# A change to a kernel

A Trainium2 kernel in raw Bass. Each change is traced through the code before it is run; then its result is given, and at the end why.

## The inputs

From the reference program:

~~~python
kernel_name = 'mk_gnn_preln_d2_gnn_r32_5f8c25'
~~~

The reference program's inputs, by name, type and shape:

~~~text
x: float32 [50000, 256]
src: int32 [75000]
dst: int32 [75000]
L0_gnn_W: float32 [3, 256, 256]
L0_gnn_al: float32 [3, 8, 32]
L0_gnn_ar: float32 [3, 8, 32]
L0_gnn_b: float32 [3, 256]
L1_gnn_Wq: float32 [256, 256]
L1_gnn_bq: float32 [256]
L1_gnn_Wk: float32 [256, 256]
L1_gnn_bk: float32 [256]
L1_gnn_Wv: float32 [256, 256]
L1_gnn_bv: float32 [256]
L1_gnn_Wo: float32 [256, 256]
L1_gnn_bo: float32 [256]
~~~

## The kernel

This version passes the check below. Parts that the changes do not touch are left out, as marked.

~~~python
import concourse.bass as bass
from concourse import mybir
from contextlib import ExitStack
F32 = mybir.dt.float32
BF16 = mybir.dt.bfloat16
F16 = mybir.dt.float16
I32 = mybir.dt.int32
ALU = mybir.AluOpType
ACT = mybir.ActivationFunctionType
AX = mybir.AxisListType
N = 50000
E = 75000
F = 256
HEADS = 8
HD = F // HEADS
P = 128
BATCH = 7
NBK = 392
NBATCH = NBK // BATCH
ROW = F + HEADS
T = 588
# ... lines 22 to 24 left out
    def __init__(self, eng, sem, per=0, turn=0, base=0):
        self.eng, self.sem, self.per, self.k = eng, sem, per, 0
# ... lines 27 to 35 left out
class Scope:
# ... lines 37 to 39 left out
    def sb(self, name, shape, dt=F32):
        return self.ctx.enter_context(self.nc.sbuf_tensor(f"{self.tag}_{name}", shape, dt))
    def ps(self, name, shape, dt=F32):
        return self.ctx.enter_context(self.nc.psum_tensor(f"{self.tag}_{name}", shape, dt))
    def sem(self, name):
        self.sems.append(self.ctx.enter_context(self.nc.semaphore(f"{self.tag}_{name}")))
        return self.sems[-1]
# ... lines 47 to 50 left out
                def _(sp):
                    for sem in self.sems:
                        sp.sem_clear(sem)
# ... lines 54 to 57 left out
        block = ctx.enter_context(nc.Block())
        @block.gpsimd
        def _(pool):
            pool.memset(k.ones[:], 1.0).then_inc(filled, 1)
            pool.iota(k.iota_f[:], pattern=[[1, P]], base=0, channel_multiplier=0,
                      allow_small_or_imprecise_dtypes=True).then_inc(filled, 1)
            pool.wait_ge(filled, 2)
            pool.affine_select(out=k.ident[:], in_=k.ones[:], compare_op=ALU.is_equal, fill=0.0,
                               base=0, pattern=[[1, P]], channel_multiplier=-1).then_inc(filled, 1)
            pool.affine_select(out=k.tri_f[:], in_=k.ones[:], compare_op=ALU.is_gt, fill=0.0,
                               base=0, pattern=[[1, P]], channel_multiplier=-1).then_inc(filled, 1)
        @block.vector
        def _(dve):
            dve.wait_ge(filled, 4)
            dve.tensor_copy(k.ones_b[:], k.ones[:]).then_inc(cast, 1)
            dve.wait_ge(cast, 1)
class Constants:
    def __init__(self, s):
        self.pool_dma = [s.sem(f"pool_dma{i}") for i in range(4)]
        self.pool_count = [0] * 4
# ... lines 78 to 82 left out
        self.ones_b = s.sb("ones_b", [P, P], BF16)
NP = NBK * P
# ... lines 85 to 97 left out
        self.last = s.sb(f"last{tag}", [P, NBK])
# ... lines 99 to 108 left out
class Beside:
    def __init__(self, one):
        self.one, self.n, self.due, self.pace = one, 0, 0.0, 0.0
    def more(self, n):
        for _ in range(min(n, NBK - self.n)):
# ... lines 114 to 122 left out
RP = 4
def sort_and_project(nc, k, src, dst, graphs, x, table):
    W = HALO + T
    NG = 2
    BC = 4
    NT = 4 * P + 1
    with ExitStack() as ctx:
# ... lines 130 to 134 left out
        place = s.sb("place", [P, T])
# ... lines 136 to 140 left out
        rows = s.sb("rows", [P, 1])
# ... lines 142 to 154 left out
        before = s.sb("before", [P, NG * 2, NT], BF16)
# ... lines 156 to 169 left out
        xin = s.sb("xin", [P, RP, BATCH, F])
# ... lines 171 to 179 left out
        stats_ready, variances, roots, inverted, scaled, hid, hid_turned, hid_copied, multiplied, taken = (s.sem(n) for n in (
            "stats_ready", "variances", "roots", "inverted", "scaled", "hid", "hid_turned", "hid_copied", "multiplied",
            "taken"))
        x_loaded = [s.sem(f"x_loaded{i}") for i in range(RP)]
        table_stored = [s.sem(f"table_stored{i}") for i in range(2)]
# ... lines 185 to 195 stand in the diff
        @block.sync
        def _(sp):
            sp.wait_ge(cleared, 2)
# ... lines 199 to 208 left out
            def store(a):
                sp.wait_ge(taken, (a.i + 1) * BATCH + 1)
                sp.dma_start(table[bass.ds(a.i * (BATCH * P), BATCH * P), :].rearrange("(b p) f -> p b f", p=P),
                             rows_out[:, a.q]).then_inc(table_stored[a.q], 16)
            def first():
                for h in range(RP):
                    load(Batch(0, h, ring=RP))
            def batch(a, after):
                if after >= RP:
                    load(a.plus(RP))
                store(a)
            turns = NBATCH // RP
# ... lines 221 to 229 left out
            for q in range(2):
                sp.wait_ge(table_stored[q], 16 * (NBATCH // 2))
        @block.gpsimd
        def _(pool):
# ... lines 234 to 245 left out
            pool.memset(both[:], 0.0).then_inc(counted, 1)
            pool.wait_ge(counted, 10)
            pool.wait_ge(sorted_, 1)
# ... lines 249 to 255 stand in the diff
                for i in range(BC):
                    for r in range(2):
                        c = g * BC + i
# ... lines 259 to 271 stand in the diff
                i, b = n // BATCH, n % BATCH
                if b == 0:
                    dve.wait_ge(scaled, i + 1)
                dve.wait_ge(hid_turned, n)
                dve.tensor_scalar(hidden[:, n % RP, :], xin[:, i % RP, b, :], rstd[:, i % RP, b:b + 1], move[:, i % RP, b:b + 1],
                                  ALU.mult, ALU.add).then_inc(hid, 1)
            def statistics(n):
                i, b = n // BATCH, n % BATCH
                if b == 0:
                    dve.wait_ge(x_loaded[i % RP], (i // RP + 1) * 32)
                dve.bn_stats(stats[:, i % RP, b, :], xin[:, i % RP, b, :]).then_inc(stats_ready, 1)
            def variance(i):
                dve.wait_ge(stats_ready, (i + 1) * BATCH + i)
                dve.sem_inc(passed, 1)
# ... lines 286 to 541 left out
        def _(act):
# ... lines 543 to 557 left out
            def first():
                for h in range(2):
                    root(Batch(0, h, ring=RP))
                act.sem_inc(hid_copied, RP - 1)
                rectify(Batch(0, 0, ring=RP), 0)
                act.sem_inc(taken, 1)
            def batch(a, after):
                for b in range(BATCH):
                    ahead(rectify, a, b, 1, after)
                    take(a, b)
                if after >= 2:
                    root(a.plus(2))
# ... lines 570 to 640 left out
def load_weights(nc, k, W, al, ar, b, w_o, b_o):
    L = 3
    with ExitStack() as ctx:
# ... lines 644 to 649 left out
        loaded, chain, moved = s.sem("loaded"), s.sem("chain"), s.sem("moved")
        split = s.sem("split")
        block = ctx.enter_context(nc.Block())
        @block.sync
        def _(sp):
# ... lines 655 to 661 left out
            sp.dma_start(k.b2_row[:], b[2:3].to_broadcast([P, F])).then_inc(loaded, 16)
            sp.dma_start(k.w_o[:], w_o.rearrange("(c p) n -> p c n", p=P)).then_inc(loaded, 16)
            sp.dma_start(rest[:], b_o.rearrange("(o n) -> o n", o=1)).then_inc(loaded, 16)
# ... lines 665 to 671 left out
        def _(dve):
# ... lines 673 to 684 left out
            for j, r in enumerate((rest[:], rest2[:])):
                for i in range(3):
                    ch.link(dve.tensor_copy(part[:, j, i, :], r))
# ... lines 688 to 694 stand in the diff
        block = ctx.enter_context(nc.Block())
        @block.sync
# ... lines 697 to 703 stand in the diff
        v = x[bass.ds(i * (BATCH * P), BATCH * P), :].rearrange("(b p) f -> p b f", p=P)
        sp.dma_start(to[:, 0:a, :], v[:, 0:a, :]).then_inc(loaded, 16)
        sp.dma_start(to[:, a:BATCH, :], v[:, a:BATCH, :]).then_inc(loaded, 16)
    else:
        n0 = (NBATCH - 1) * BATCH * P
        sp.dma_start(to[:, 0:a, :], x[n0:n0 + a * P, :].rearrange("(b p) f -> p b f", p=P)).then_inc(loaded, 16)
        sp.dma_start(to[0:TAIL_REST, a, :], x[n0 + a * P:N, :]).then_inc(loaded, 16)
RG = 4
# ... lines 712 to 714 left out
TURNS = 4
class Batch:
    def __init__(self, turn, h, i=None, ring=RG, size=BATCH):
        self.turn, self.h, self.ring, self.size = turn, h, ring, size
        self.i = turn * ring + h if i is None else i
        self.s, self.q, self.round = h % ring, h % 2, turn + h // ring
        self.pairs = turn * (ring // 2) + h // 2
    def plus(self, d):
        return Batch(self.turn, self.h + d, self.i + d, self.ring, self.size)
    def n(self, b):
        return self.i * self.size + b, (self.h * self.size + b) % 2
def ahead(one, a, b, d, after):
    if b + d < a.size:
        if after >= 0:
            one(a, b + d)
    elif after >= 1:
        one(a.plus(1), b + d - a.size)
def over_batches(eng, first, batch, batches=NBATCH, ring=RG, size=BATCH):
    first()
    looped = batches // ring - 1
    with eng.Fori(0, looped) as turn, eng.register() as number:
        for h in range(ring):
            eng.reg_mov(number, turn * ring + h)
            i = eng.snap(number, min_val=0, max_val=looped * ring - 1)
            batch(Batch(turn, h, i, ring, size), ring)
    left = batches - looped * ring
    for h in range(left):
        batch(Batch(looped, h, ring=ring, size=size), left - 1 - h)
class EdgeSoftmax:
    STEPS = 9
    def __init__(self, nc, k, s, graph, scale):
# ... lines 746 to 760 left out
        self.passed = s.sem("soft_passed")
        self.walled = [s.sem(f"walled{i}") for i in range(RG)]
# ... lines 763 to 827 left out
        last = self.graph.last[:, bass.ds(a.i * BATCH, BATCH)]
        return dve.tensor_tensor(to, self.share[:].rearrange("p (b h) -> p b h", h=HEADS),
                                 last.unsqueeze(2).to_broadcast([P, BATCH, HEADS]), ALU.subtract)
class OneHot:
    def __init__(self, nc, k, s, graph):
        self.nc, self.k, self.graph = nc, k, graph
        self.rows = s.sb("onehot", [P, RG, BATCH, P])
# ... lines 835 to 850 left out
    def copy(self, act, a, g):
        act.wait_ge(self.turned, a.i * 2 + (g + 1))
        n = G0 if g == 0 else BATCH - G0
        self.nc.scalar.copy(self.cols[:, g, 0:n, :].rearrange("p b n -> p (b n)"),
                            self.p_turn[:, 0:n * P]).then_inc(self.copied, 1)
def gat_layer(nc, k, graph, table_in, layer, table_out):
    with ExitStack() as ctx:
        s = Scope(nc, ctx, f"gat{layer}")
        rows = k.rows[:].rearrange("p (s b j c) -> p s b j c", s=RG, b=BATCH, j=2)
        place = s.sb("place", [P, RG, BATCH], I32)
        logit = s.sb("logit", [P, 2, BH])
        mean = s.sb("mean", [P, 2, F])
        mean_t = s.sb("mean_t", [P, TURNS, 2, P])
        out_rows = s.sb("out_rows", [P, 2, BATCH, ROW])
# ... lines 865 to 869 left out
        p_next = [s.ps(f"p_next{i}", [P, 512]) for i in range(2)]
# ... lines 871 to 874 left out
        gathered, before = k.pool_dma[0:RG], k.pool_count[0:RG]
        loaded = [s.sem(f"loaded{i}") for i in range(RG)]
        stored = [s.sem(f"stored{i}") for i in range(2)]
        block = ctx.enter_context(nc.Block())
        turns = NBATCH // RG
        def ring(a, b):
            return (a.h * BATCH + b) % TURNS
        each_er = p_er[:, 0:BATCH * 2 * HEADS].rearrange("p (b c) -> p b c", c=2 * HEADS)
        @block.gpsimd
        def _(pool):
            def gather(a):
                pool.wait_ge(placed, a.i + 1)
                for b in range(BATCH):
                    pool.wait_ge(averaged, a.n(b)[0] + 1)
                    pool.sem_inc(passed, 1)
                    pool.indirect_dma_start(rows[:, a.s, b, 0, :], None, table_in,
                                            bass.IndirectOffsetOnAxis(place[:, a.s, b:b + 1], 0),
                                            bounds_check=N - 1, oob_is_err=False).then_inc(gathered[a.s], 16)
# ... lines 893 to 907 left out
            def first():
                for h in range(RG):
                    soft.load_walls(sp, Batch(0, h))
                for h in range(RG):
                    sp.wait_ge(averaged, (h + 1) * BATCH)
                    load_own(Batch(0, h))
            def batch(a, after):
                if after >= RG:
                    sp.wait_ge(averaged, (a.i + 1) * BATCH + AHEAD)
                    load_own(a.plus(RG))
                    soft.load_walls(sp, a.plus(RG))
                store(a)
# ... lines 920 to 1111 left out
            def finish(a, b):
                n, q = a.n(b)
                act.wait_ge(product, n + TURNS)
                if b == 0:
                    act.wait_ge(stored[a.q], a.pairs * 16)
                nc.scalar.copy(out_rows[:, a.q, b, :], p_next[q][:, 0:ROW])
                nc.scalar.copy(k.er[:, bass.ds(n * (2 * HEADS), 2 * HEADS)], p_next[q][:, ROW:WCOLS]).then_inc(row_done, 1)
# ... lines 1119 to 1145 left out
def last_gat_layer(nc, k, graph, table_in, x, x_out):
    with ExitStack() as ctx:
        s = Scope(nc, ctx, "gat2")
        rows = k.rows[:].rearrange("p (s b j c) -> p s b j c", s=RG, b=BATCH, j=2)
        place = s.sb("place", [P, RG, BATCH], I32)
        logit = s.sb("logit", [P, 2, BH])
        x_rows = s.sb("x_rows", [P, RG, BATCH, F])
# ... lines 1153 to 1160 left out
        gathered, before = k.pool_dma[0:RG], k.pool_count[0:RG]
        loaded = [s.sem(f"loaded{i}") for i in range(RG)]
        x_loaded = [s.sem(f"x_loaded{i}") for i in range(RG)]
        stored = [s.sem(f"stored{i}") for i in range(RG)]
        block = ctx.enter_context(nc.Block())
        turns = NBATCH // RG
# ... lines 1167 to 1171 left out
            def gather(a):
                pool.wait_ge(placed, a.i + 1)
                for b in range(BATCH):
                    pool.wait_ge(averaged, a.n(b)[0] + 1)
                    pool.sem_inc(passed, 1)
                    pool.indirect_dma_start(rows[:, a.s, b, 0, :], None, table_in,
                                            bass.IndirectOffsetOnAxis(place[:, a.s, b:b + 1], 0),
                                            bounds_check=N - 1, oob_is_err=False).then_inc(gathered[a.s], 16)
# ... lines 1180 to 1185 left out
        def _(sp):
# ... lines 1187 to 1197 left out
            def first():
                for h in range(RG):
                    soft.load_walls(sp, Batch(0, h))
                for h in range(RG):
                    load_own(Batch(0, h))
                for h in range(2):
                    load_x(Batch(0, h))
            def batch(a, after):
                if after >= 2:
                    load_x(a.plus(2), after == 2)
                store(a)
                if after >= RG:
                    load_own(a.plus(RG))
                    soft.load_walls(sp, a.plus(RG))
# ... lines 1212 to 1215 left out
        def _(dve):
# ... lines 1217 to 1249 left out
            def first():
# ... lines 1251 to 1274 left out
            def batch(a, after):
# ... lines 1276 to 1311 left out
        def _(pe):
# ... lines 1313 to 1320 left out
            def add_up(a, b):
                n, _ = a.n(b)
                pe.wait_ge(messages, n + 1)
                pe.wait_ge(averaged, n + (AHEAD + 1 - SUMS))
                nc.tensor.matmul(sums(a, b)[:, 0:ROW], hot.rows[:, a.s, b, :], rows[:, a.s, b, 0, :],
                                 start=True, stop=False, skip_group_check=True)
                if b == 0:
                    pe.wait_ge(x_loaded[a.s], (a.round + 1) * 32)
# ... lines 1329 to 1332 left out
            def first():
# ... lines 1334 to 1346 left out
            def batch(a, after):
# ... lines 1348 to 1362 left out
        def _(act):
# ... lines 1364 to 1367 left out
            def first():
                a, then = Batch(0, 0), Batch(0, 1)
                for g in range(2):
                    hot.copy(act, a, g)
                copy_own(a)
                for g in range(2):
                    hot.copy(act, then, g)
                soft.exponentiate(act, a)
                copy_own(then)
                soft.exponentiate(act, then)
            def batch(a, after):
                for b in range(BATCH):
                    if b == 0 and after >= 2:
                        hot.copy(act, a.plus(2), 0)
                    if b == 1 and after >= 2:
                        hot.copy(act, a.plus(2), 1)
                    if b == 2 and after >= 2:
                        copy_own(a.plus(2))
# ... lines 1386 to 1392 stand in the diff
    with ExitStack() as ctx:
        s = Scope(nc, ctx, tag)
        xin = s.sb("xin", [P, RP, BATCH, F])
# ... lines 1396 to 1400 left out
        hidden_t = s.sb("hidden_t", [P, RP, 2, P])
        rows = [s.sb(f"rows{m}", [P, 2, BATCH, part[1]]) for m, part in enumerate(parts)]
# ... lines 1403 to 1408 stand in the diff
                "passed", "chain", "chain_scale", "variances", "roots", "scaled", "hidden_ready",
                "hidden_turned", "copied", "multiplied", "taken"))
        loaded = [s.sem(f"loaded{i}") for i in range(RP)]
        stored = [s.sem(f"stored{i}") for i in range(2)]
        block = ctx.enter_context(nc.Block())
        turns = NBATCH // RP
        HID0, RING0, TAKEN0 = (RP - 1) * BATCH, RP - 1, products - 1
        def batch_of(turn, h):
            return Batch(turn, h, ring=RP)
        def block_of(a, b):
            m = a.h * BATCH + b
            return a.i * BATCH + b, m % RP, m % products
        @block.sync
# ... lines 1422 to 1427 stand in the diff
                if two:
                    sp.wait_ge(own_summed, (a.i + 1) * BATCH)
# ... lines 1430 to 1448 stand in the diff
            eng.wait_ge(multiplied, n)
            to = hidden_t[:, r].rearrange("p c n -> p (c n)")
            if two:
                nc.scalar.copy(to, turned[r][:, 0:F]).then_inc(copied, 1)
            else:
                eng.tensor_copy(to, turned[r][:, 0:F]).then_inc(copied, 1)
        @block.vector
        def _(dve):
            def statistics(a, b):
                if b == 0:
                    dve.wait_ge(loaded[a.s], (a.round + 1) * 32)
                last = dve.bn_stats(stats[:, a.s, b, :], xin[:, a.s, b, :])
                if b == BATCH - 1:
                    ch = Chain(dve, chain, per=2, turn=a.i)
                    ch.link(last)
                    dve.sem_inc(passed, 1)
# ... lines 1465 to 1476 left out
            def take(a, b):
                n, _, r = block_of(a, b)
                dve.wait_ge(multiplied, n + (1 + RING0))
                if b == 0:
                    dve.wait_ge(stored[a.q], a.pairs * (16 * len(parts)))
                for m, (_, _, _, cols, bias) in enumerate(parts):
                    last = dve.tensor_tensor(rows[m][:, a.q, b, 0:cols], product[m][r][:, 0:cols], bias, ALU.add)
                last.then_inc(taken, 1)
            def multiply_own(a, b):
                n, _, _ = block_of(a, b)
                dve.wait_ge(taken, n + (1 + TAKEN0))
# ... lines 1488 to 1493 left out
            def first():
                for h in range(2):
                    for b in range(BATCH):
                        statistics(batch_of(0, h), b)
                scale(batch_of(0, 0))
                if two:
                    dve.sem_inc(taken, TAKEN0)
                else:
                    dve.sem_inc(copied, RING0)
                    copy(dve, batch_of(0, 0), 0)
            def batch(a, after):
# ... lines 1505 to 1518 left out
        def _(act):
# ... lines 1520 to 1529 left out
            def take(a, b):
                n, _, r = block_of(a, b)
                act.wait_ge(multiplied, n + (1 + RING0))
                if b == 0:
                    act.wait_ge(stored[a.q], a.pairs * (16 * len(parts)))
# ... lines 1535 to 1537 left out
                last.then_inc(taken, 1)
            def first():
                act.sem_inc(hid, HID0)
                for h in range(2):
                    root(batch_of(0, h))
                for b in range(3):
                    relu(batch_of(0, 0), b)
                if two:
                    act.sem_inc(copied, RING0)
                    copy(act, batch_of(0, 0), 0)
                else:
                    act.sem_inc(taken, TAKEN0)
            def batch(a, after):
                for b in range(BATCH):
                    ahead(relu, a, b, 3, after)
                    if two:
                        ahead(lambda a, b: copy(act, a, b), a, b, 1, after)
                    else:
                        take(a, b)
                if after >= 2:
                    root(a.plus(2))
            over_batches(act, first, batch, ring=RP)
        @block.tensor
        def _(pe):
# ... lines 1562 to 1568 left out
            def multiply(a, b):
                n, r, out = block_of(a, b)
                pe.wait_ge(copied, n + (1 + RING0))
                pe.wait_ge(taken, n)
# ... lines 1573 to 1577 left out
            def first():
                pe.sem_inc(hid_turned, RING0)
                pe.sem_inc(multiplied, RING0)
                for b in range(2):
                    turn_hidden(batch_of(0, 0), b)
            def batch(a, after):
                for b in range(BATCH):
                    ahead(turn_hidden, a, b, 2, after)
                    multiply(a, b)
# ... lines 1587 to 1589 left out
def dot_layer(nc, k, graph, q_table, kv_table, x_in, x_out):
    KV = 2 * F
    SHARE = F - HEADS
    with ExitStack() as ctx:
        s = Scope(nc, ctx, "dot")
        rows = k.rows[:, 0:RG * BATCH * KV].rearrange("p (s b c) -> p s b c", s=RG, b=BATCH)
# ... lines 1596 to 1601 stand in the diff
        mean_t = s.sb("mean_t", [P, TURNS, 2, P])
        hot = OneHot(nc, k, s, graph)
        soft = EdgeSoftmax(nc, k, s, graph, SCALE)
        p_q = [s.ps(f"p_q{i}", [P, 512]) for i in range(2)]
        p_sum = [s.ps(f"p_sum{i}", [P, 512]) for i in range(2)]
        p_mean = s.ps("p_mean", [P, 512])
        p_next = s.ps("p_next", [P, 512])
        (placed, spread, own_ready, chain_dot, dotted, messages, summed, own_weighed, averaged, mean_turned, mean_copied, product,
# ... lines 1610 to 1615 stand in the diff
        x_loaded = [s.sem(f"x_loaded{i}") for i in range(2)]
        stored = [s.sem(f"stored{i}") for i in range(2)]
        block = ctx.enter_context(nc.Block())
        turns = NBATCH // RG
        def ring(a, b):
# ... lines 1621 to 1637 stand in the diff
        def _(sp):
            def load_own(a):
                sp.dma_start(own_v[:, a.s],
                             kv_table[bass.ds(a.i * (BATCH * P), BATCH * P), F:KV].rearrange("(b p) f -> p b f", p=P)
                             ).then_inc(loaded[a.s], 16)
            def load_q(a):
                sp.dma_start(q_rows[:, a.q], q_table[bass.ds(a.i * (BATCH * P), BATCH * P), :].rearrange(
                    "(b p) f -> p b f", p=P)).then_inc(q_loaded[a.q], 16)
            def load_x(a):
                sp.wait_ge(stored[a.q], a.pairs * 32)
# ... lines 1648 to 1654 stand in the diff
                    sp.dma_start(x_out[n0:n0 + m * P, :].rearrange("(b p) f -> p b f", p=P),
                                 x_rows[:, a.q, 0:m, :]).then_inc(stored[a.q], 16)
                    sp.dma_start(x_out[n0 + m * P:N, :], x_rows[0:TAIL_REST, a.q, m, :]).then_inc(stored[a.q], 16)
                else:
                    v = x_out[bass.ds(a.i * (BATCH * P), BATCH * P), :].rearrange("(b p) f -> p b f", p=P)
                    sp.dma_start(v[:, 0:m, :], x_rows[:, a.q, 0:m, :]).then_inc(stored[a.q], 16)
                    sp.dma_start(v[:, m:BATCH, :], x_rows[:, a.q, m:BATCH, :]).then_inc(stored[a.q], 16)
            def first():
                for h in range(2):
                    load_q(Batch(0, h))
                for h in range(RG):
                    soft.load_walls(sp, Batch(0, h))
                for h in range(RG):
                    load_own(Batch(0, h))
                load_x(Batch(0, 0))
                for h in range(2):
                    sp.wait_ge(spread, (h + 1) * BATCH + 1)
                    load_q(Batch(0, h + 2))
            def batch(a, after):
                if after >= 1:
                    load_x(a.plus(1))
                if after >= RG:
                    sp.wait_ge(spread, (a.i + 3) * BATCH + 1)
                    load_q(a.plus(RG))
                    sp.wait_ge(averaged, (a.i + 1) * BATCH + AHEAD)
                    load_own(a.plus(RG))
                    soft.load_walls(sp, a.plus(RG))
                store(a, after == 0)
            over_batches(sp, first, batch)
            for q in range(2):
                sp.wait_ge(stored[q], 32 * (NBATCH // 2))
        @block.vector
        def _(dve):
            def make_place(a):
                dve.wait_ge(gathered[a.s], a.round * (16 * BATCH) + before[a.s])
                dve.tensor_copy(place[:, a.s, :], graph.index[:, bass.ds(a.i * BATCH, BATCH)]).then_inc(placed, 1)
            def multiply_q(a, b):
                n, q = a.n(b)
                if b == 0:
                    dve.wait_ge(gathered[a.s], (a.round + 1) * (16 * BATCH) + before[a.s])
# ... lines 1695 to 1703 left out
            def weigh(a, b):
                v = rows[:, a.s, b, F:KV].rearrange("p (h d) -> p h d", h=HEADS)
                w = soft.weight[:, a.q, b * HEADS:(b + 1) * HEADS]
                dve.tensor_tensor(v, v, w.unsqueeze(2).to_broadcast([P, HEADS, HD]), ALU.mult).then_inc(messages, 1)
            def weigh_own(a, b):
                n, q = a.n(b)
                if b == 0:
                    dve.wait_ge(loaded[a.s], (a.round + 1) * 16)
                dve.wait_ge(summed, n + 1)
                v = own_v[:, a.s, b, :].rearrange("p (h d) -> p h d", h=HEADS)
                dve.scalar_tensor_tensor(out=v, in0=p_sum[q][:, 0:HEADS].unsqueeze(2).to_broadcast([P, HEADS, HD]),
                                         scalar=1.0, in1=v, op0=ALU.add, op1=ALU.mult).then_inc(own_weighed, 1)
            def average(a, b):
                n, q = a.n(b)
                dve.wait_ge(own_weighed, n + 1)
# ... lines 1719 to 1731 stand in the diff
                for h in range(RG):
                    make_place(Batch(0, h))
                for h in range(RG):
                    hot.make(dve, Batch(0, h))
# ... lines 1736 to 1760 left out
            def batch(a, after):
                for b in range(BATCH):
# ... lines 1763 to 1786 left out
                    ahead(weigh_own, a, b, 3, after)
                    if b == 1 and after >= RG:
                        make_place(a.plus(RG))
                    ahead(sum_heads, a.plus(2), b, 4, after - 2)
# ... lines 1791 to 1797 stand in the diff
            def spread_q(a, b):
                n, q = a.n(b)
# ... lines 1800 to 1803 left out
                if b == 0:
                    pe.wait_ge(q_loaded[a.q], (a.pairs + 1) * 16)
                nc.tensor.matmul(p_q[q][:, 0:QROW], hot.cols[:, g, b - g * G0, :], q_rows[:, a.q, b, :],
                                 start=True, stop=True).then_inc(spread, 1)
            def add_up(a, b):
                n, q = a.n(b)
                pe.wait_ge(messages, n + 1)
                pe.wait_ge(averaged, n + (AHEAD - 1))
                nc.tensor.matmul(p_sum[q][:, 0:QROW], hot.rows[:, a.s, b, :], rows[:, a.s, b, SHARE:KV],
                                 start=True, stop=True).then_inc(summed, 1)
            def turn_mean(a, b):
                n, q = a.n(b)
                pe.wait_ge(averaged, n + (AHEAD + 1))
                pe.wait_ge(mean_copied, n)
                for c in range(2):
                    last = nc.tensor.transpose(p_mean[:, c * P:(c + 1) * P], mean[:, q, c * P:(c + 1) * P], k.ident[:])
                last.then_inc(mean_turned, 1)
# ... lines 1821 to 1831 stand in the diff
                pe.sem_inc(spread, 1)
                a, then, last = (Batch(0, h) for h in range(3))
# ... lines 1834 to 1854 left out
            def batch(a, after):
# ... lines 1856 to 1870 left out
        def _(act):
            def copy_own(a, b):
                n, q = a.n(b)
                act.wait_ge(spread, n + 2)
                nc.scalar.copy(own[:, a.q, b * HEADS:(b + 1) * HEADS], p_q[q][:, F:QROW]).then_inc(own_ready, 1)
            def copy_mean(a, b):
                n, q = a.n(b)
# ... lines 1878 to 1883 stand in the diff
                for g in range(2):
                    hot.copy(act, a, g)
# ... lines 1886 to 1897 left out
                for g in range(2):
                    hot.copy(act, last, g)
                for b in range(5):
                    copy_own(last, b)
# ... lines 1902 to 1907 stand in the diff
                        hot.copy(act, a.plus(3), 1)
                    if b == 6 and after >= 2:
                        soft.exponentiate(act, a.plus(2))
                    ahead(copy_mean, a, b, 2, after)
            over_batches(act, first, batch)
STATE = ROW + HEADS
def any_degrees_layer(nc, k, tag, keys, others, table, side, finish, scale=None):
    dot = scale is not None
    cols, side_cols, at = (2 * F, QROW, F) if dot else (ROW, HEADS, 0)
    state = nc.dram_tensor(f"{tag}_state", (NP, STATE), F32, kind="Internal").ap()
    with ExitStack() as ctx:
# ... lines 1919 to 1925 left out
        rows = s.sb("rows", [P, cols])
# ... lines 1927 to 1942 left out
        (loaded, cleared, emptied, chain, asked, diag_ready, key_spread, logits, logits_spread, maxima, powered,
         messages, summed, updated, passed) = (s.sem(n) for n in (
             "loaded", "cleared", "emptied", "chain", "asked", "diag_ready", "key_spread", "logits",
             "logits_spread", "maxima", "powered", "messages", "summed", "updated", "passed"))
        arrived, before = k.pool_dma, list(k.pool_count)
        block = ctx.enter_context(nc.Block())
        full, rest = E // T, E % T
        @block.sync
        def _(sp):
            sp.wait_ge(cleared, 1)
            for to, of in ((key_i, keys), (oth_i, others)):
                for lo, hi in ((0, 112), (112, full)):
                    sp.dma_start(to[lo:hi, :], of[lo * T:hi * T].rearrange("(p t) -> p t", t=T)).then_inc(loaded, 16)
                sp.dma_start(to[full:full + 1, 0:rest],
                             of[full * T:E].rearrange("(p t) -> p t", p=1)).then_inc(loaded, 16)
            for i in range(NBATCH):
                sp.dma_start(state[i * BATCH * P:(i + 1) * BATCH * P, :].rearrange("(b p) c -> p b c", p=P),
                             empty[:]).then_inc(emptied, 16)
            sp.wait_ge(emptied, 16 * NBATCH)
        @block.gpsimd
        def _(pool):
            pool.wait_ge(emptied, 16 * NBATCH)
            with pool.Fori(0, T) as t:
                pool.wait_ge(arrived[3], t * 16 + before[3])
                pool.wait_ge(asked, t + 1)
                pool.sem_inc(passed, 1)
                for i, (to, of, c, bound) in enumerate(((old, state, 0, NP), (rows, table, 1, N), (mine, side, 0, NP))):
                    pool.indirect_dma_start(to[:], None, of, bass.IndirectOffsetOnAxis(ask[:, c:c + 1], 0),
                                            bounds_check=bound - 1, oob_is_err=False).then_inc(arrived[i], 16)
                pool.wait_ge(updated, t + 1)
                pool.sem_inc(passed, 1)
                pool.indirect_dma_start(state, bass.IndirectOffsetOnAxis(ask[:, 2:3], 0), new[:], None,
                                        bounds_check=NP - 1, oob_is_err=False).then_inc(arrived[3], 16)
# ... lines 1976 to 2054 left out
        def _(act):
            with act.Fori(0, T) as t:
                act.wait_ge(maxima, t + 1)
                nc.scalar.activation(powers[:], diffs[:, 0], ACT.Exp)
                nc.scalar.activation(message[:, 0:HEADS], diffs[:, 1], ACT.Exp).then_inc(powered, 1)
# ... lines 2060 to 2064 left out
        block = ctx.enter_context(nc.Block())
        @block.sync
        def _(sp):
            sp.dma_start(er_table.rearrange("(b p) h -> p b h", p=P),
                         k.er[:].rearrange("p (b h) -> p b h", h=2 * HEADS)[:, :, 0:HEADS]).then_inc(written, 16)
            sp.wait_ge(written, 16)
def finish_nodes(nc, k, tag, state, kind, layer=0, table_out=None, x_in=None, x_out=None):
    with ExitStack() as ctx:
# ... lines 2073 to 2076 left out
        mean_t = s.sb("mean_t", [P, 2, P])
# ... lines 2078 to 2080 left out
        p_next = s.ps("p_next", [P, 512])
        loaded, x_loaded, x_cleared, chain, divided, turned, copied, product, made, stored = (s.sem(n) for n in (
            "loaded", "x_loaded", "x_cleared", "chain", "divided", "turned", "copied", "product", "made", "stored"))
        block = ctx.enter_context(nc.Block())
# ... lines 2085 to 2117 left out
        def _(dve):
            dve.memset(x_row[:], 0.0).then_inc(x_cleared, 1)
            PER = {"table": 3, "sum": 4, "product": 3}[kind]
            def one(b, have):
# ... lines 2122 to 2140 left out
                if kind == "product":
                    dve.wait_ge(product, b + 1)
                    dve.tensor_tensor(out_row[:, 0:F], p_next[:, 0:F], x_row[:], ALU.add).then_inc(made, 1)
# ... lines 2144 to 2146 left out
        def _(pe):
            def one(b, have):
# ... lines 2149 to 2161 left out
                last.then_inc(product, 1)
# ... lines 2163 to 2165 left out
        def _(act):
            def one(b, have):
                if kind == "table":
# ... lines 2169 to 2173 left out
                    act.wait_ge(product, b + 1)
                    nc.scalar.copy(out_row[:], p_next[:, 0:ROW])
                    nc.scalar.copy(k.er[:, bass.ds(b * (2 * HEADS), 2 * HEADS)], p_next[:, ROW:WCOLS]).then_inc(made, 1)
                else:
                    act.wait_ge(turned, b + 1)
                    nc.scalar.copy(mean_t[:].rearrange("p c n -> p (c n)"), p_mean[:, 0:F]).then_inc(copied, 1)
# ... lines 2180 to 2182 left out
def gnn_kernel(nc, x, src, dst, W, al, ar, b, w_qkv, b_qkv, w_o, b_o, out):
    with ExitStack() as ctx:
# ... lines 2185 to 2189 left out
        k.w_o = s.sb("w_o", [P, 2, F])
        k.bias_parts = s.sb("bias_parts", [3, F], BF16)
        k.b2_parts = s.sb("b2_parts", [3, F], BF16)
        k.er = s.sb("er", [P, NBK * 2 * HEADS])
        by_dst, by_src = (Graph(s, lambda name, shape: nc.dram_tensor(name, shape, F32, kind="Internal").ap(), g)
# ... lines 2195 to 2200 stand in the diff
        make_constants(nc, k)
        load_weights(nc, k, W, al, ar, b, w_o, b_o)
        sort_and_project(nc, k, src, dst, (by_dst, by_src), x, tables[0])
        k.rows = s.sb("rows", [P, RG * BATCH * 2 * ROW])
        crowded = nc.values_load(k.crowded[0:1, 0:1].bitcast(mybir.dt.uint32), min_val=0, max_val=1)
        dealt = list(k.pool_count)
# ... lines 2207 to 2210 left out
        if_fit, k.pool_count = k.pool_count, dealt
        with nc.Else():
            for layer in range(3):
                write_er(nc, k, layer, er_table)
                kind = "sum" if layer == 2 else "table"
                any_degrees_layer(nc, k, f"any{layer}", dst, src, tables[layer % 2], er_table,
                                  lambda state: finish_nodes(nc, k, f"end{layer}", state, kind, layer,
                                                             tables[(layer + 1) % 2], x, x2))
# ... lines 2219 to 2230 stand in the diff
                              lambda state: finish_nodes(nc, k, "end3", state, "product", x_in=x2, x_out=out), SCALE)
def kernel(x, src, dst, L0_gnn_W, L0_gnn_al, L0_gnn_ar, L0_gnn_b, L1_gnn_Wq, L1_gnn_bq, L1_gnn_Wk, L1_gnn_bk,
# ... lines 2233 to 2239 left out
    w_qkv = np.concatenate([head_major(np.asarray(w).T) for w in (L1_gnn_Wq, L1_gnn_Wk, L1_gnn_Wv)], axis=1)
    b_qkv = np.concatenate([head_major(b) for b in (L1_gnn_bq, L1_gnn_bk, L1_gnn_bv)])
# ... lines 2242 to 2254 left out
~~~

## The check

Each version is built for the chip and then run in the instruction-level simulator with its race detector on. The run must end, and the outputs must be finite and agree with the reference within bounds. A version can fail by a data race, a semaphore race, a deadlock, NaN or inf, wrong values, a read of memory that it has not written, or a refusal by the build. The simulator fills memory that was never written with NaN and refuses most reads of bytes that still belong to an earlier tile.

## Change 1, to the kernel above

~~~diff
--- before.py
+++ after.py
@@ -185,11 +185,11 @@
         there_at, back_at, dealt_at, count_at, flags_at = {}, {}, {}, [], []
         loaded, cleared, counted, chain = (s.sem(n) for n in ("loaded", "cleared", "counted", "chain"))
         ready_there, there, ready_back, back = (s.sem(n) for n in ("ready_there", "there", "ready_back", "back"))
-        compared, rows_found, listed, asked, passed = (s.sem(n) for n in (
-            "compared", "rows_found", "listed", "asked", "passed"))
-        sorted_, dealt, dealt_turned, dealt_taken, flagged, flags_summed, walled, stored = (s.sem(n) for n in (
-            "sorted", "dealt", "dealt_turned", "dealt_taken", "flagged", "flags_summed", "walled", "stored"))
-        fetched, fetched_before = k.pool_dma[0], k.pool_count[0]
+        compared, rows_found, asked, passed = (s.sem(n) for n in ("compared", "rows_found", "asked", "passed"))
+        sorted_, dealt, dealt_turned, dealt_taken, flagged, flags_summed, walled = (s.sem(n) for n in (
+            "sorted", "dealt", "dealt_turned", "dealt_taken", "flagged", "flags_summed", "walled"))
+        fetched, listed, stored = k.pool_dma[0:3]
+        fetched_before, listed_before, stored_before = k.pool_count[0:3]
         block = ctx.enter_context(nc.Block())
         full, rest = E // T, E % T
         blocks = [(i * P, P) for i in range(NBK // P)] + [(NBK // P * P, NBK % P)]
@@ -249,7 +249,7 @@
             for g, graph in enumerate(graphs):
                 pool.dma_start(graph.edges[0:2 * P, :].rearrange("(p r) c -> p (r c)", r=2), pair[0][:, g, :]).then_inc(listed, 16)
                 pool.dma_start(graph.edges[2 * P:2 * P + 2, :], none[0:2, 0:P]).then_inc(listed, 16)
-            pool.wait_ge(listed, 64)
+            pool.wait_ge(listed, listed_before + 64)
             pool.wait_ge(asked, 1)
             pool.sem_inc(passed, 1)
             for g, graph in enumerate(graphs):
@@ -259,13 +259,14 @@
                         pool.indirect_dma_start(window[:, c, r * P:(r + 1) * P], None, graph.edges,
                                                 bass.IndirectOffsetOnAxis(ask[:, r, c:c + 1], 0),
                                                 bounds_check=2 * P + 1, oob_is_err=False).then_inc(fetched, 16)
-            k.pool_count[0] += 16 * NG * BC * 2
+            for i, n in enumerate((16 * NG * BC * 2, 64, 64)):
+                k.pool_count[i] += n
             pool.wait_ge(walled, 1)
             for g, graph in enumerate(graphs):
                 pool.dma_start(graph.walls[0:3 * P, :].rearrange("(i p) c -> p i c", p=P),
                                both[:, g, 0:3, 0:WALL]).then_inc(stored, 16)
                 pool.dma_start(graph.walls[3 * P:NBK, :], both[0:NBK - 3 * P, g, 3, 0:WALL]).then_inc(stored, 16)
-            pool.wait_ge(stored, 64)
+            pool.wait_ge(stored, stored_before + 64)
         @block.vector
         def _(dve):
             def normalise(n):
@@ -688,7 +689,7 @@
                     if i < 2:
                         ch.link(dve.tensor_tensor(r, r, part[:, j, i, :], ALU.subtract))
             dve.sem_inc(split, 1)
-def load_qkv(nc, k, w_qkv, b_qkv):
+def load_qkv(nc, k, w_qkv, b_qkv, b_o):
     with ExitStack() as ctx:
         s = Scope(nc, ctx, "weights_qkv")
         loaded = s.sem("loaded")
@@ -697,7 +698,8 @@
         def _(sp):
             sp.dma_start(k.w_qkv[:], w_qkv.rearrange("(c p) n -> p c n", p=P)).then_inc(loaded, 16)
             sp.dma_start(k.b_qkv_row[:], b_qkv.rearrange("(o n) -> o n", o=1).to_broadcast([P, 3 * F])).then_inc(loaded, 16)
-            sp.wait_ge(loaded, 32)
+            sp.dma_start(k.b_o_row[:], b_o.rearrange("(o n) -> o n", o=1).to_broadcast([P, F])).then_inc(loaded, 16)
+            sp.wait_ge(loaded, 48)
 def load_nodes(sp, x, to, i, loaded, last):
     a = TAIL_FULL
     if not last:
@@ -1386,7 +1388,7 @@
                     if b == 6 and after >= 2:
                         soft.exponentiate(act, a.plus(2))
             over_batches(act, first, batch)
-def project(nc, k, tag, x, parts, er=None):
+def project(nc, k, tag, x, parts, more, x_more, er=None):
     padded = x.shape[0] == NP
     two = len(parts) > 1
     products = 2 if two else RP
@@ -1403,6 +1405,9 @@
         turned = [s.ps(f"turned{i}", [P, 512]) for i in range(RP)]
         product = [[s.ps(f"product{m}{i}", [P, 512]) for i in range(products)] for m in range(len(parts))]
         own = s.sb("own", [P, F])
+        x_rows = k.rows[:, 0:2 * BATCH * F].rearrange("p (q b f) -> p q b f", q=2, b=BATCH)
+        added = s.sem("added")
+        more_stored = [s.sem(f"more_stored{i}") for i in range(2)]
         (own_product, own_summed, passed, chain, chain_scale, variances, roots, scaled, hid, hid_turned, copied, multiplied, taken) = (
             s.sem(n) for n in (
                 "own_product", "own_summed",
@@ -1422,6 +1427,7 @@
         def _(sp):
             def load(a, last=False):
                 sp.wait_ge(hid, a.i * BATCH)
+                sp.wait_ge(added, a.i)
                 load_nodes(sp, x, xin[:, a.s], a.i, loaded[a.s], last and not padded)
             def store(a):
                 sp.wait_ge(taken, (a.i + 1) * BATCH + TAKEN0)
@@ -1430,19 +1436,37 @@
                 for m, part in enumerate(parts):
                     sp.dma_start(part[0][bass.ds(a.i * (BATCH * P), BATCH * P), :].rearrange("(b p) f -> p b f", p=P),
                                  rows[m][:, a.q]).then_inc(stored[a.q], 16)
+            def store_more(a):
+                sp.wait_ge(added, a.i + (RP + 1))
+                sp.dma_start(x_more[bass.ds(a.i * (BATCH * P), BATCH * P), :].rearrange("(b p) f -> p b f", p=P),
+                             x_rows[:, a.q]).then_inc(more_stored[a.q], 16)
             for h in range(RP):
                 load(batch_of(0, h))
             with sp.Fori(0, turns - 2) as turn:
                 for h in range(RP):
                     load(batch_of(turn, h + RP))
+                    store_more(batch_of(turn, h))
                     store(batch_of(turn, h))
             for h in range(2 * RP):
                 a = batch_of(turns - 2, h)
                 if h < RP:
                     load(a.plus(RP), h == RP - 1)
+                store_more(a)
                 store(a)
             for q in range(2):
+                sp.wait_ge(more_stored[q], 16 * (NBATCH // 2))
                 sp.wait_ge(stored[q], 16 * (NBATCH // 2) * len(parts))
+        @block.gpsimd
+        def _(pool):
+            def add_more(a):
+                pool.wait_ge(loaded[a.s], (a.round + 1) * 32)
+                pool.wait_ge(more_stored[a.q], a.pairs * 16)
+                pool.tensor_tensor(x_rows[:, a.q], xin[:, a.s], more.unsqueeze(1).to_broadcast([P, BATCH, F]),
+                                   ALU.add).then_inc(added, 1)
+            pool.sem_inc(added, RP)
+            with pool.Fori(0, turns) as turn:
+                for h in range(RP):
+                    add_more(batch_of(turn, h))
         def copy(eng, a, b):
             n, r, _ = block_of(a, b)
             eng.wait_ge(hid_turned, n + (1 + RING0))
@@ -1596,6 +1620,7 @@
         own_v = s.sb("own_v", [P, RG, BATCH, F])
         q_rows = s.sb("q_rows", [P, 2, BATCH, QROW])
         x_rows = s.sb("x_rows", [P, 2, BATCH, F])
+        out_rows = s.sb("out_rows", [P, TURNS, F])
         place = s.sb("place", [P, RG, BATCH], I32)
         own = s.sb("own_logit", [P, 2, BH])
         mean = s.sb("mean", [P, 2, F])
@@ -1610,6 +1635,7 @@
          row_done, passed) = (s.sem(n) for n in (
              "placed", "spread", "own_ready", "chain_dot", "dotted", "messages", "summed", "own_weighed", "averaged",
              "mean_turned", "mean_copied", "product", "row_done", "passed"))
+        taken = s.sem("taken")
         gathered, before = k.pool_dma[0:RG], k.pool_count[0:RG]
         loaded = [s.sem(f"loaded{i}") for i in range(RG)]
         q_loaded = [s.sem(f"q_loaded{i}") for i in range(2)]
@@ -1621,17 +1647,32 @@
             return (a.h * BATCH + b) % TURNS
         @block.gpsimd
         def _(pool):
-            def gather(a):
-                pool.wait_ge(placed, a.i + 1)
+            def gather(a, b):
+                if b == 0:
+                    pool.wait_ge(placed, a.i + 1)
+                pool.wait_ge(averaged, a.n(b)[0] + 1)
+                pool.sem_inc(passed, 1)
+                pool.indirect_dma_start(rows[:, a.s, b, 0:KV], None, kv_table,
+                                        bass.IndirectOffsetOnAxis(place[:, a.s, b:b + 1], 0),
+                                        bounds_check=N - 1, oob_is_err=False).then_inc(gathered[a.s], 16)
+            def finish(a, b):
+                if b == 0:
+                    pool.wait_ge(x_loaded[a.q], (a.pairs + 1) * 16)
+                pool.wait_ge(taken, a.n(b)[0] + 1)
+                v = x_rows[:, a.q, b, :]
+                pool.tensor_tensor(v, v, out_rows[:, ring(a, b), :], ALU.add).then_inc(row_done, 1)
+            def first():
+                for h in range(RG):
+                    for b in range(BATCH):
+                        gather(Batch(0, h), b)
+                for b in range(2):
+                    gather(Batch(0, RG), b)
+            def batch(a, after):
                 for b in range(BATCH):
-                    pool.wait_ge(averaged, a.n(b)[0] + 1)
-                    pool.sem_inc(passed, 1)
-                    pool.indirect_dma_start(rows[:, a.s, b, 0:KV], None, kv_table,
-                                            bass.IndirectOffsetOnAxis(place[:, a.s, b:b + 1], 0),
-                                            bounds_check=N - 1, oob_is_err=False).then_inc(gathered[a.s], 16)
-            with pool.Fori(0, turns) as turn:
-                for h in range(RG):
-                    gather(Batch(turn, h))
+                    ahead(gather, a.plus(RG), b, 2, after - RG)
+                    finish(a, b)
+            pool.sem_inc(row_done, TURNS - 1)
+            over_batches(pool, first, batch)
             for h in range(RG):
                 k.pool_count[h] += turns * 16 * BATCH
         @block.sync
@@ -1648,7 +1689,7 @@
                 sp.dma_start(x_rows[:, a.q], x_in[bass.ds(a.i * (BATCH * P), BATCH * P), :].rearrange(
                     "(b p) f -> p b f", p=P)).then_inc(x_loaded[a.q], 16)
             def store(a, last=False):
-                sp.wait_ge(row_done, (a.i + 1) * BATCH)
+                sp.wait_ge(row_done, (a.i + 1) * BATCH + (TURNS - 1))
                 m = TAIL_FULL
                 if last:
                     n0 = (NBATCH - 1) * BATCH * P
@@ -1719,13 +1760,6 @@
                 dve.wait_ge(mean_turned, n)
                 dve.tensor_tensor(mean[:, q], p_sum[q][:, HEADS:QROW], own_v[:, a.s, b, :],
                                   ALU.add).then_inc(averaged, 1)
-            def finish(a, b):
-                n, q = a.n(b)
-                dve.wait_ge(product, n + TURNS)
-                if b == 0:
-                    dve.wait_ge(x_loaded[a.q], (a.pairs + 1) * 16)
-                v = x_rows[:, a.q, b, :]
-                dve.tensor_tensor(v, p_next[:, 0:F], v, ALU.add).then_inc(row_done, 1)
             def first():
                 dve.sem_inc(averaged, AHEAD)
                 dve.sem_inc(chain_dot, 1)
@@ -1791,7 +1825,6 @@
                     if b == 4 and after >= RG:
                         hot.make(dve, a.plus(RG))
                     ahead(average, a, b, 3, after)
-                    finish(a, b)
             over_batches(dve, first, batch)
         @block.tensor
         def _(pe):
@@ -1821,11 +1854,11 @@
             def multiply(a, b):
                 n, q = a.n(b)
                 pe.wait_ge(mean_copied, n + 1)
-                pe.wait_ge(row_done, n)
+                pe.wait_ge(taken, n)
                 for c in range(2):
-                    nc.tensor.matmul(p_next[:, 0:F], mean_t[:, ring(a, b), c, :], k.w_o[:, c, :], start=(c == 0), stop=False)
-                nc.tensor.matmul(p_next[:, 0:F], k.ones_b[0:3, :], k.bias_parts[:],
-                                 start=False, stop=True).then_inc(product, 1)
+                    last = nc.tensor.matmul(p_next[:, 0:F], mean_t[:, ring(a, b), c, :], k.w_o[:, c, :],
+                                            start=(c == 0), stop=(c == 1))
+                last.then_inc(product, 1)
             def first():
                 pe.sem_inc(mean_turned, 1)
                 pe.sem_inc(product, TURNS - 1)
@@ -1878,6 +1911,11 @@
                 act.wait_ge(mean_turned, n + 2)
                 act.wait_ge(product, n)
                 nc.scalar.copy(mean_t[:, ring(a, b)].rearrange("p c n -> p (c n)"), p_mean[:, 0:F]).then_inc(mean_copied, 1)
+            def finish(a, b):
+                n, _ = a.n(b)
+                act.wait_ge(product, n + TURNS)
+                act.wait_ge(row_done, n)
+                nc.scalar.copy(out_rows[:, ring(a, b), :], p_next[:, 0:F]).then_inc(taken, 1)
             def first():
                 act.sem_inc(own_ready, 1)
                 a, then, last = (Batch(0, h) for h in range(3))
@@ -1902,6 +1940,7 @@
             def batch(a, after):
                 for b in range(BATCH):
                     ahead(copy_own, a.plus(2), b, 5, after - 2)
+                    finish(a, b)
                     if b == 0 and after >= 3:
                         hot.copy(act, a.plus(3), 0)
                     if b == 3 and after >= 3:
@@ -2195,6 +2234,7 @@
                           for g in range(2))
         tables = [nc.dram_tensor(f"table{i}", (NP, ROW), F32, kind="Internal").ap() for i in range(2)]
         x2 = nc.dram_tensor("x2", (NP, F), F32, kind="Internal").ap()
+        x2_more = nc.dram_tensor("x2_more", (NP, F), F32, kind="Internal").ap()
         er_table = nc.dram_tensor("er_table", (NP, HEADS), F32, kind="Internal").ap()
         q_table = nc.dram_tensor("q_table", (NP, QROW), F32, kind="Internal").ap()
         kv_table = nc.dram_tensor("kv_table", (NP, 2 * F), F32, kind="Internal").ap()
@@ -2219,12 +2259,14 @@
         with ExitStack() as late:
             k.w_qkv = late.enter_context(nc.sbuf_tensor("w_qkv", [P, 2, 3 * F], F32))
             k.b_qkv_row = late.enter_context(nc.sbuf_tensor("b_qkv_row", [P, 3 * F], F32))
-            load_qkv(nc, k, w_qkv, b_qkv)
+            k.b_o_row = late.enter_context(nc.sbuf_tensor("b_o_row", [P, F], F32))
+            load_qkv(nc, k, w_qkv, b_qkv, b_o)
             project(nc, k, "qkv", x2, [(q_table, QROW, k.w_qkv[:, :, 0:F], F, k.b_qkv_row[:, 0:F]),
-                                       (kv_table, 2 * F, k.w_qkv[:, :, F:3 * F], 2 * F, k.b_qkv_row[:, F:3 * F])])
+                                       (kv_table, 2 * F, k.w_qkv[:, :, F:3 * F], 2 * F, k.b_qkv_row[:, F:3 * F])],
+                    k.b_o_row[:], x2_more)
         if_crowded, k.pool_count = k.pool_count, if_fit
         with nc.If(crowded == FITS):
-            dot_layer(nc, k, by_src, q_table, kv_table, x2, out)
+            dot_layer(nc, k, by_src, q_table, kv_table, x2_more, out)
         k.pool_count = if_crowded
         with nc.Else():
             any_degrees_layer(nc, k, "any3", src, dst, kv_table, q_table,
~~~

### Trace

1. The diff, hunk by hunk.
 - `sort_and_project`: `listed` and `stored` stop being scope semaphores and become `k.pool_dma[1]` and `[2]`. Their waits gain `listed_before` and `stored_before`, and `pool_count` grows by 64 for each.
 - `load_qkv`: a third DMA, into `k.b_o_row`, with a wait of 48.
 - `project` names: `x_rows` over `k.rows`, plus `added` and `more_stored[2]`.
 - `project` sync: `load` waits on `added`; `store_more` writes `x_more`.
 - `project` gpsimd: a new block with `add_more`.
 - `dot_layer` buffers: `out_rows [P, TURNS, F]` and semaphore `taken`.
 - `dot_layer` gpsimd: gathers are interleaved with `finish`, which adds into `x_rows`.
 - `store` waits with `TURNS - 1` added; the DVE `finish` is removed; PE `multiply` waits `taken` and drops the bias matmul.
 - ACT: a new `finish` copies `p_next` to `out_rows`.
 - `gnn_kernel`: `x2_more`, `b_o_row` and new arguments.

2. Do the shared semaphores in the sort carry the right totals? Two graphs times two DMAs times 16 gives 64 on `listed`, and the same on `stored`. Both waits ask for the old count plus 64, and `for i, n in enumerate((16 * NG * BC * 2, 64, 64))` records them. `pool_count` is read before the update, and `dealt = list(k.pool_count)` is taken after the sort. Counts agree. Lines 286 to 541 are left out, so another use of these names there cannot be checked.

3. `load_qkv`: three DMAs of 16 make 48. `b_o` has F elements, broadcast to `[P, F]`. `k.b_o_row` is allocated before the call and written before `project` reads it. Fine.

4. `x_rows` in `project`: 2*7*256 = 3584 elements out of 4*7*2*264 = 14784, so the view fits. The Pool operands (`xin`, `b_o_row`, `x_rows`) are all in SBUF; the Trainium skill's PSUM page forbids GpSimd only from PSUM, so they are legal.

5. What does `added` count? `pool.sem_inc(added, RP)` gives 4, and each `add_more` adds 1. After D completed adds the value is 4 + D.
 `store_more(a)` waits `added` for `a.i + (RP + 1)`, so D must be at least a.i + 1. For batch 0 it needs 5, hence add 0 is complete before `x_rows` slot 0 is stored. Correct.
 In the other direction, `pool.wait_ge(more_stored[a.q], a.pairs * 16)`: batch 2 has pairs = 1 and waits for 16, the store of batch 0. Correct.

6. Does the wait in `load` protect the slot of `xin` that `add_more` reads? `load(a)` for a.i of 4 or more overwrites slot a.i % 4, last read by the add of batch a.i - 4. It therefore needs D of at least a.i - 3, which is `added` of a.i + 1. The line is `sp.wait_ge(added, a.i)`, which only asks D of at least a.i - 4.
 - a.i = 0 to 3: no earlier reader; the values 0 to 3 are met.
 - a.i = 4: the wait is for 4, which the bare `sem_inc(added, RP)` already supplies. D may be 0, while `add_more` of batch 0 is reading `xin[:, 0]`.
 - a.i = 5: the wait is for 5, met when D = 1, so add 0 is done; the slot belongs to add 1.
 - a.i = 28: D of at least 24 means batches 0 to 23 are done; the slot's reader is batch 24.
 - a.i = 55: D of at least 51 covers up to batch 50; the reader is batch 51.
 Every reload is one add short.

7. Could the neighbouring `hid` wait have been the pattern, and does it close the gap? `HID0 = (RP - 1) * BATCH` is 21, so `wait_ge(hid, 28)` for batch 4 needs all 7 hidden blocks of batch 0. There the offset is RP - 1, which suits a wait of a.i * BATCH. `added` starts at RP instead, which suits only `store_more`. The `hid` wait orders the load behind ACT work, whose chain starts from `loaded`; `hid` cannot show that Pool has finished.

8. Does any other route order add 0 before load 4? On sync the loop body is `load(batch_of(turn, h + RP))`, then `store_more(batch_of(turn, h))`, then `store`. The wait for 5 in `store_more(0)` stands after load 4 is issued. It orders add 0 before load 5, which uses a different slot. In general `store_more(i)` proves add i after the load of i + 4 has gone out. `added` is waited on only by sync in the printed lines, and `store(i)`, which follows `store_more(i)`, also comes after the load of i + 4, so `taken` and `stored` cannot bring add i to that load. The Pool add waits `loaded[0]` for 32 and then runs freely. A `[P, 7*256]` two-input add takes several microseconds by the GPSIMD page of the Trainium skill, so the read has real width. Nothing orders the load's DMA write to `xin[:, 0]` with the Pool read.

9. Is the Pool's `loaded[a.s]` wait itself at risk? It needs 32 for round 0; load 4 pushes `loaded[0]` towards 64 only after `hid` has shown that batch 0 was loaded. A late Pool passes at any value from 32, so data of batch 4 could even be read as batch 0. This is the same gap seen from the other side.

10. `dot_layer`, out_rows ring. ACT `finish(n)` overwrites slot n % 4, read by Pool at n - 4, so n - 3 Pool finishes are needed. `row_done` starts at `TURNS - 1` = 3, so waiting for n gives n - 3. Correct. Pool waits `taken` for n + 1; PE waits `taken` for n before rewriting `p_next`. `store` waits for (a.i + 1) * 7 + 3. All agree.

11. Can the interleaved gathers block? Pool issues gather n + 30 before finish n, and it needs `averaged` at n + 31. `AHEAD` is not printed; if it is about 28, 3 averages past n are needed. ACT's copy of the mean for n needs products only to n - 4, which need no finish of n. No cycle is visible, though the PE order is partly left out. `placed` is waited on at b == 0 only, and Pool issues its gathers in order.

12. Weighing: the reload of `xin` in `project` races the Pool add in every batch from 4 on, on every schedule as an ordering matter, and it is met before `dot_layer`. Build refusal or deadlock has no line behind it. The forecast is a data race in SBUF on `xin`, between the sync load and the `add_more` read.

Verdict before the run: it fails with a data race (chance of passing: 4 in 100).

### Result

The version failed with a data race.

~~~text
RaceCondition: Single-core race (core 0)
WRITE(qkv_xin) without proper synchronization with prior op READ(qkv_xin) which is Pool instruction #1220, but this WRITE is only synchronized with Pool instructions through #1219. The current op is SDMA packets on HWDGE queue of SP (qSPDynamicHW) engines 0,1,2,3,4,5,6,7,8,9,10,11,12,13,14,15 (#823 on engine 0).
Prior Instruction I-19314 :  PL TensorTensor wait:S[qkv_more_stored0]>=R[Pool_tmp_19311] out=[dt.float32@kept_rows_set:[[14784, 128], [1, 1792]]] in=[dt.float32@qkv_xin_set:[[7168, 128], [1, 1792]], dt.float32@b_o_row_set:[[256, 128], [0, 7], [1, 256]]] op=AluOpType.add  update:S[qkv_added]++1
Current Instruction I-19064 :  SP DMACopy out=[dt.float32@qkv_xin_set:[[7168, 128], [256, 5], [1, 256]], R64[SP_bcreg0_lo:SP_bcreg0_hi]] in=[dt.float32@x2_set:R[SP_tmp_19062][[256, 128], [32768, 5], [1, 256]], R64[SP_bcreg0_lo:SP_bcreg0_hi]] queue=qSPDynamicHW mode=Copy oob_is_err=True cce_op=AluOpType.bypass single_packet=False ant_dge_precooked=True  update:S[qkv_loaded0]+=16
~~~

## Trying a fix

Step 6 found it: SP DMACopy I-19064 writes the `qkv_xin` slot counted by `qkv_loaded0`. Pool TensorTensor I-19314, #1220, still reads it, while the write is ordered only through Pool #1219. This is the one-add shortage of `sp.wait_ge(added, a.i)`; the wait must ask for one more.

~~~diff
--- before.py
+++ after.py
@@ -1428,5 +1428,5 @@
             def load(a, last=False):
                 sp.wait_ge(hid, a.i * BATCH)
-                sp.wait_ge(added, a.i)
+                sp.wait_ge(added, a.i + 1)
                 load_nodes(sp, x, xin[:, a.s], a.i, loaded[a.s], last and not padded)
             def store(a):
~~~

Load 4 now waits for 5 and load i for add i - 4, so every slot is free before its DMA write. Loads 0 to 3 need at most 4, which `sem_inc(added, RP)` supplies. Add i needs at most the store of batch i - 2, issued before load i + 4, so no cycle forms. The remaining risk is `dot_layer`, not reached before: its interleaved gathers and `finish` rest partly on left-out lines, though the printed counts agree. Chance of passing: 87 in 100.

The patched version failed with a data race.

~~~text
RaceCondition: Single-core race (core 0)
WRITE(dot_place) without proper synchronization with prior op READ(dot_place) that updates kept_pool_dma1 to 4896, but this WRITE only waited on kept_pool_dma1 >= 4880.
Prior Instruction I-21636 :  PL DMACopy out=[dt.float32@kept_rows_set+4608:[[14784, 128], [1, 512]]] in=[dt.float32@kv_table_set:[[512, 50176], [1, 512]], dt.int32@dot_place_set+9:[[28, 128], [1, 1]], R[Pool_val_49999_21634]] queue=qPoolDynamic mode=Copy oob_is_err=False cce_op=AluOpType.bypass single_packet=False ant_dge_precooked=False  update:S[kept_pool_dma1]+=16
Current Instruction I-22634 : DVE TensorCopy out=[dt.int32@dot_place_set+7:[[28, 128], [1, 7]]] in=[dt.int32@kept_index1_set:R[DVE_tmp_22641][[392, 128], [1, 7]]]  update:S[dot_placed]++1
~~~

### A second try, on top of the first

The first fault is gone: the run is past `project`, and a second fault that it hid shows. `make_place` of batch 5 waits for 4880 on `kept_pool_dma1`: 64 from the sort, three layers of 1568, and round 0's 112. The gather that brings it to 4896 is the eighth in slot 1, yet it reads `place+9`, block 2, ahead of that write. Inside the loop `after` is `RG`, so `ahead(gather, a.plus(RG), b, 2, after - RG)` gets 0. Its `elif after >= 1` branch never runs, and blocks 0 and 1 of batches 5 to 55 are skipped, with the `placed` wait at `b == 0`. A lead of 30 would need 30 + 364 gathers, two beyond 392. A lead of exactly `RG` batches gives 28 + 364 = 392 and restores every `placed` wait.

~~~diff
--- before.py
+++ after.py
@@ -1666,9 +1666,8 @@
                     for b in range(BATCH):
                         gather(Batch(0, h), b)
-                for b in range(2):
-                    gather(Batch(0, RG), b)
             def batch(a, after):
                 for b in range(BATCH):
-                    ahead(gather, a.plus(RG), b, 2, after - RG)
+                    if after >= RG:
+                        gather(a.plus(RG), b)
                     finish(a, b)
             pool.sem_inc(row_done, TURNS - 1)
~~~

Each slot now gets seven gathers a round, so `make_place` waits for all reads of its slot and the first gather waits for `placed`. Gather n + 28 stands before finish n; batches up to a + 3 are already gathered when Pool enters batch a, while the three spare `row_done` counts let ACT run ahead until `make_place` of a + 4. That makes a cycle unlikely. Left-out DVE and PE order, and faults later in `dot_layer`, remain the risk. Chance of passing: 85 in 100.

The patched version passed the check.

The run confirms that both races are gone and that the left-out orders allow a lead of 28; the patched version was not run on a chip. The first try said of `dot_layer` that "the printed counts agree"; that was false for the gathers, because the printed `over_batches`, `ahead` and `after - RG` already showed that blocks 0 and 1 of batches 5 to 55 were skipped. The two patches together cure both faults without extra order. It gives up the two-block head start: gather n + 28 now stands before finish n, where the change meant gather n + 30. The interleaving with `finish` stays. The totals of 1568 per layer rest partly on left-out `pool_count` lines, though they add up to 4880.

## Why change 1 failed

The reload of an `xin` slot needs the add that last read it, and `added` counts that add only at a.i + 1, with the credit of `RP` included. Before the change the `hid` wait stood alone and Pool had no reader of `xin` in `project`; `hid` does not cover the add that last read the slot.

The second rule is about `place`. `make_place` may overwrite a slot only when every gather that reads it is counted, and a gather may read it only after `placed`. The old `gather(a)` waited for `placed` before each batch and issued seven gathers, which is what the wait on `gathered` counts. The new `gather` waits only at `b == 0`, and the loop never reached that block, so both halves failed together.

The counting rules come from the code. A chip is exposed too: the architecture page of the Trainium skill calls unsynced concurrent access to the same memory a real hazard. Corrupted values on a chip: not run.

The trace in hindsight. The forecast was right. Step 6 decided it: the wait "only asks D of at least a.i - 4", one add short. Steps 7 and 8 rightly rule out `hid` and `store_more` as cover.

Step 9 is a side remark: data of batch 4 "could even be read as batch 0" follows from the same gap; not run.

Step 11 is false where it says that Pool issues gather n + 30 before finish n: inside the loop it issues no gather at b of 5 and 6. The gathers that Pool does issue are in order, but from batch 5 on the one at `b == 0`, which alone waits for `placed`, is not among them, so the order does not protect the others. It took the distance from the call and did not put the loop's `after` into `ahead`. The second message, met once the first race was cured, bears this out: a gather read `place` without its `placed` wait. The skipped gathers also leave `gathered` two increments of 16 (32) below what `multiply_q` waits for at batch 5.

Step 12 saw no line behind a deadlock. The missing increments are such a line, but the race on `place` ended that run first, so a deadlock was not shown.

Step 2 rests partly on left-out lines; the patched version keeps the `listed` and `stored` change and passes.

To carry over. When a second engine starts reading a ring slot that a DMA reloads, compute the semaphore's value after the slot's last read, initial credit included, and compare it with the reload's wait. A wait copied from a neighbour whose credit differs can be one short. When a helper's guard takes a difference such as `after - RG`, put the loop's own value into it and count the calls for each slot.
